# Reordering the start of each attention batch: first head's stack loads, previous batch's output projection and gating, accumulator clear, and value split across SP, PE, ACT and DVE

A Trainium2 kernel in raw Bass, reviewed for correctness before it was run.

## The reference

~~~python
import numpy as np
import jax
import jax.numpy as jnp
def _softmax(x, axis=-1):
    return jax.nn.softmax(x, axis=axis)
def _gelu(x):
    return jax.nn.gelu(x, approximate=True)
def _silu(x):
    return jax.nn.silu(x)
def _sigmoid(x):
    return jax.nn.sigmoid(x)
def _layernorm(x, axis=-1, eps=1e-05):
    m = jnp.mean(x, axis=axis, keepdims=True)
    v = jnp.var(x, axis=axis, keepdims=True)
    return (x - m) / jnp.sqrt(v + eps)
def _scatter_add(tgt, idx, src, axis=0):
    return tgt.at[idx].add(src)
def _segment_sum(src, seg, n):
    return jax.ops.segment_sum(src, seg, n)
kernel_name = 'mk_metaformer_d1_conv_nchw256_r2_97c587'
def setup_inputs(seed: int=0):
    np.random.seed(seed)
    _w = jnp.asarray
    def _rec_inputs():
        import jax
        import jax.numpy as jnp
        _gk = jax.random.key(seed)
        x = -0.0005207 + 1.001 * jax.random.normal(jax.random.fold_in(_gk, 1), (8, 128, 32, 32), jnp.float32)
        return x
    x = _rec_inputs()
    def _L0_conv_setup():
        import jax, jax.numpy as jnp
        import numpy as np
        B, C, H, W = (8, 128, 32, 32)
        HEADS, DH = (8, 32)
        INNER = HEADS * DH
        SCALE = DH ** (-0.5)
        def conv2d(x, w, stride=1, pad=0):
            return jax.lax.conv_general_dilated(x, w, (stride, stride), [(pad, pad), (pad, pad)], dimension_numbers=('NCHW', 'OIHW', 'NCHW'))
        def fixed_pos_emb(h, w):
            half = C // 2
            inv_freq = 1.0 / 10000.0 ** (jnp.arange(0, half, 2, dtype=jnp.float32) / half)
            hs = jnp.linspace(-1.0, 1.0, h)
            ws = jnp.linspace(-1.0, 1.0, w)
            sinu_h = hs[:, None] * inv_freq[None, :]
            sinu_w = ws[:, None] * inv_freq[None, :]
            part_w = jnp.broadcast_to(sinu_w.T[:, None, :], (C // 4, h, w))
            part_h = jnp.broadcast_to(sinu_h.T[:, :, None], (C // 4, h, w))
            sinu = jnp.concatenate([part_w, part_h], axis=0)
            return jnp.concatenate([jnp.sin(sinu), jnp.cos(sinu)], axis=0)[None]
        def rotate_every_two(t):
            t2 = t.reshape(*t.shape[:-1], -1, 2)
            x1, x2 = (t2[..., 0], t2[..., 1])
            return jnp.stack([-x2, x1], axis=-1).reshape(t.shape)
        def rotary_sin_cos(n):
            seq = jnp.linspace(-1.0, 1.0, n)[:, None]
            scales = jnp.logspace(0.0, np.log(5.0) / np.log(2.0), DH // 4, base=2.0).astype(jnp.float32)
            freqs = seq * scales[None, :] * jnp.pi
            xs = jnp.broadcast_to(freqs[:, None, :], (n, n, DH // 4))
            ys = jnp.broadcast_to(freqs[None, :, :], (n, n, DH // 4))
            sin = jnp.concatenate([jnp.sin(xs), jnp.sin(ys)], axis=-1).reshape(n * n, DH // 2)
            cos = jnp.concatenate([jnp.cos(xs), jnp.cos(ys)], axis=-1).reshape(n * n, DH // 2)
            sin = jnp.repeat(sin, 2, axis=-1)[None, None]
            cos = jnp.repeat(cos, 2, axis=-1)[None, None]
            return (sin, cos)
        def split_heads(t):
            return t.reshape(B, HEADS, DH, H * W).transpose(0, 1, 3, 2)
        key = jax.random.key(seed)
        ks = jax.random.split(key, 7)
        x = jax.random.normal(ks[0], (B, C, H, W), dtype=jnp.float32)
        wq = jax.random.normal(ks[1], (INNER, C, 1, 1), dtype=jnp.float32) * 0.05
        wk = jax.random.normal(ks[2], (INNER, C, 3, 3), dtype=jnp.float32) * 0.02
        wv = jax.random.normal(ks[3], (INNER, C, 3, 3), dtype=jnp.float32) * 0.02
        mix = jax.random.normal(ks[4], (HEADS, HEADS), dtype=jnp.float32)
        wo = jax.random.normal(ks[5], (2 * C, INNER, 1, 1), dtype=jnp.float32) * 0.05
        bo = jnp.zeros((2 * C,), dtype=jnp.float32)
        return {'x': x, 'wq': wq, 'wk': wk, 'wv': wv, 'mix': mix, 'wo': wo, 'bo': bo}
    _L0_conv_all = _L0_conv_setup()
    _L0_conv_in = {k: v for k, v in _L0_conv_all.items() if k in ('wq', 'wk', 'wv', 'mix', 'wo', 'bo')}
    del _L0_conv_all
    def _L0_ffn_setup():
        import jax, jax.numpy as jnp
        import numpy as np
        TOP_K = 2
        LN_EPS = 1e-05
        key = jax.random.key(seed)
        ks = jax.random.split(key, 8)
        B, S, D, E, H = (16, 512, 128, 8, 512)
        x = jax.random.normal(ks[0], (B, S, D), dtype=jnp.float32)
        Wr = jax.random.normal(ks[1], (D, E), dtype=jnp.float32) * 0.1
        br = jnp.zeros((E,), dtype=jnp.float32)
        ln_g = jnp.ones((E, D), dtype=jnp.float32)
        ln_b = jnp.zeros((E, D), dtype=jnp.float32)
        W1 = jax.random.normal(ks[2], (E, D, H), dtype=jnp.float32) * (1.0 / np.sqrt(D))
        b1 = jnp.zeros((E, H), dtype=jnp.float32)
        W2 = jax.random.normal(ks[3], (E, H, D), dtype=jnp.float32) * (1.0 / np.sqrt(H))
        b2 = jnp.zeros((E, D), dtype=jnp.float32)
        return {'x': x, 'Wr': Wr, 'br': br, 'ln_g': ln_g, 'ln_b': ln_b, 'W1': W1, 'b1': b1, 'W2': W2, 'b2': b2}
    _L0_ffn_all = _L0_ffn_setup()
    _L0_ffn_in = {k: v for k, v in _L0_ffn_all.items() if k in ('Wr', 'br', 'ln_g', 'ln_b', 'W1', 'b1', 'W2', 'b2')}
    del _L0_ffn_all
    return {'x': x, 'L0_conv_wq': _L0_conv_in['wq'], 'L0_conv_wk': _L0_conv_in['wk'], 'L0_conv_wv': _L0_conv_in['wv'], 'L0_conv_mix': _L0_conv_in['mix'], 'L0_conv_wo': _L0_conv_in['wo'], 'L0_conv_bo': _L0_conv_in['bo'], 'L0_ffn_Wr': _L0_ffn_in['Wr'], 'L0_ffn_br': _L0_ffn_in['br'], 'L0_ffn_ln_g': _L0_ffn_in['ln_g'], 'L0_ffn_ln_b': _L0_ffn_in['ln_b'], 'L0_ffn_W1': _L0_ffn_in['W1'], 'L0_ffn_b1': _L0_ffn_in['b1'], 'L0_ffn_W2': _L0_ffn_in['W2'], 'L0_ffn_b2': _L0_ffn_in['b2']}
def reference(x, L0_conv_wq, L0_conv_wk, L0_conv_wv, L0_conv_mix, L0_conv_wo, L0_conv_bo, L0_ffn_Wr, L0_ffn_br, L0_ffn_ln_g, L0_ffn_ln_b, L0_ffn_W1, L0_ffn_b1, L0_ffn_W2, L0_ffn_b2):
    import jax
    import jax.numpy as jnp
    def _L0_conv_ref(x, wq, wk, wv, mix, wo, bo):
        import jax, jax.numpy as jnp
        import numpy as np
        B, C, H, W = (8, 128, 32, 32)
        HEADS, DH = (8, 32)
        INNER = HEADS * DH
        SCALE = DH ** (-0.5)
        def conv2d(x, w, stride=1, pad=0):
            return jax.lax.conv_general_dilated(x, w, (stride, stride), [(pad, pad), (pad, pad)], dimension_numbers=('NCHW', 'OIHW', 'NCHW'))
        def fixed_pos_emb(h, w):
            half = C // 2
            inv_freq = 1.0 / 10000.0 ** (jnp.arange(0, half, 2, dtype=jnp.float32) / half)
            hs = jnp.linspace(-1.0, 1.0, h)
            ws = jnp.linspace(-1.0, 1.0, w)
            sinu_h = hs[:, None] * inv_freq[None, :]
            sinu_w = ws[:, None] * inv_freq[None, :]
            part_w = jnp.broadcast_to(sinu_w.T[:, None, :], (C // 4, h, w))
            part_h = jnp.broadcast_to(sinu_h.T[:, :, None], (C // 4, h, w))
            sinu = jnp.concatenate([part_w, part_h], axis=0)
            return jnp.concatenate([jnp.sin(sinu), jnp.cos(sinu)], axis=0)[None]
        def rotate_every_two(t):
            t2 = t.reshape(*t.shape[:-1], -1, 2)
            x1, x2 = (t2[..., 0], t2[..., 1])
            return jnp.stack([-x2, x1], axis=-1).reshape(t.shape)
        def rotary_sin_cos(n):
            seq = jnp.linspace(-1.0, 1.0, n)[:, None]
            scales = jnp.logspace(0.0, np.log(5.0) / np.log(2.0), DH // 4, base=2.0).astype(jnp.float32)
            freqs = seq * scales[None, :] * jnp.pi
            xs = jnp.broadcast_to(freqs[:, None, :], (n, n, DH // 4))
            ys = jnp.broadcast_to(freqs[None, :, :], (n, n, DH // 4))
            sin = jnp.concatenate([jnp.sin(xs), jnp.sin(ys)], axis=-1).reshape(n * n, DH // 2)
            cos = jnp.concatenate([jnp.cos(xs), jnp.cos(ys)], axis=-1).reshape(n * n, DH // 2)
            sin = jnp.repeat(sin, 2, axis=-1)[None, None]
            cos = jnp.repeat(cos, 2, axis=-1)[None, None]
            return (sin, cos)
        def split_heads(t):
            return t.reshape(B, HEADS, DH, H * W).transpose(0, 1, 3, 2)
        sinu = fixed_pos_emb(H, W)
        inp = x + 2.0 * sinu
        q = conv2d(inp, wq)
        k = conv2d(inp, wk, 1, 1)
        v = conv2d(inp, wv, 1, 1)
        q, k, v = (split_heads(q), split_heads(k), split_heads(v))
        sin, cos = rotary_sin_cos(H)
        q = q * cos + rotate_every_two(q) * sin
        k = k * cos + rotate_every_two(k) * sin
        dots = jnp.einsum('bhid,bhjd->bhij', q, k) * SCALE
        attn = jax.nn.softmax(dots, axis=-1)
        attn = jnp.einsum('bhij,hg->bgij', attn, mix)
        out = jnp.einsum('bhij,bhjd->bhid', attn, v)
        out = out.transpose(0, 1, 3, 2).reshape(B, INNER, H, W)
        o = conv2d(out, wo) + bo[None, :, None, None]
        a, g = jnp.split(o, 2, axis=1)
        return a * jax.nn.sigmoid(g)
    def _L0_ffn_ref(x, Wr, br, ln_g, ln_b, W1, b1, W2, b2):
        import jax, jax.numpy as jnp
        import numpy as np
        TOP_K = 2
        LN_EPS = 1e-05
        B, S, D = x.shape
        N = B * S
        xt = x.reshape(N, D)
        logits = xt @ Wr + br
        probs = jax.nn.softmax(logits, axis=-1)
        top_p, top_idx = jax.lax.top_k(probs, TOP_K)
        weights = top_p / top_p.sum(axis=-1, keepdims=True)
        mu = xt.mean(axis=-1, keepdims=True)
        var = ((xt - mu) ** 2).mean(axis=-1, keepdims=True)
        xn = (xt - mu) * jax.lax.rsqrt(var + LN_EPS)
        xe = xn[None, :, :] * ln_g[:, None, :] + ln_b[:, None, :]
        h = jax.nn.gelu(jnp.einsum('end,edh->enh', xe, W1) + b1[:, None, :], approximate=False)
        y = jnp.einsum('enh,ehd->end', h, W2) + b2[:, None, :]
        y_tok = jnp.transpose(y, (1, 0, 2))
        sel = jnp.take_along_axis(y_tok, top_idx[:, :, None], axis=1)
        out = (weights[:, :, None] * sel).sum(axis=1)
        return out.reshape(B, S, D)
    def _gn(v, G=32, eps=1e-05):
        B_, C_, H_, W_ = v.shape
        g = v.reshape(B_, G, C_ // G, H_, W_)
        m = jnp.mean(g, axis=(2, 3, 4), keepdims=True)
        s = jnp.var(g, axis=(2, 3, 4), keepdims=True)
        return ((g - m) / jnp.sqrt(s + eps)).reshape(v.shape)
    def _ln_c(v, eps=1e-06):
        m = jnp.mean(v, axis=1, keepdims=True)
        s = jnp.var(v, axis=1, keepdims=True)
        return (v - m) / jnp.sqrt(s + eps)
    def _ln_t(v, eps=1e-05):
        m = jnp.mean(v, axis=-1, keepdims=True)
        s = jnp.var(v, axis=-1, keepdims=True)
        return (v - m) / jnp.sqrt(s + eps)
    def _to_tokens(v):
        B_, C_, H_, W_ = v.shape
        return v.reshape(B_, C_, H_ * W_).transpose(0, 2, 1)
    def _from_tokens(t, like):
        B_, C_, H_, W_ = like.shape
        return t.transpose(0, 2, 1).reshape(B_, C_, H_, W_)
    x = x + _L0_conv_ref(_ln_c(x), L0_conv_wq, L0_conv_wk, L0_conv_wv, L0_conv_mix, L0_conv_wo, L0_conv_bo)
    t = _to_tokens(x)
    t = t + _L0_ffn_ref(_ln_t(t), L0_ffn_Wr, L0_ffn_br, L0_ffn_ln_g, L0_ffn_ln_b, L0_ffn_W1, L0_ffn_b1, L0_ffn_W2, L0_ffn_b2)
    x = _from_tokens(t, x)
    return x
_drawn_inputs = setup_inputs
def setup_inputs(seed=0):
    import zlib
    import numpy as np
    out = dict(_drawn_inputs(seed))
    spreads = {'L0_conv_bo': (0.0, 0.1),
     'L0_ffn_br': (0.0, 0.1),
     'L0_ffn_ln_g': (1.0, 0.2),
     'L0_ffn_ln_b': (0.0, 0.282),
     'L0_ffn_b1': (0.0, 0.275),
     'L0_ffn_b2': (0.0, 0.1)}
    factors = {}
    for name, (base, spread) in spreads.items():
        noise = np.random.default_rng([zlib.crc32(name.encode()), seed]).standard_normal(out[name].shape)
        drawn = base * np.exp(spread * noise) if base else spread * noise
        out[name] = jnp.asarray(drawn.astype(out[name].dtype))
    for name, factor in factors.items():
        out[name] = (out[name] * factor).astype(out[name].dtype)
    return out
~~~

## The kernel before

This version passed the check below.

Parts that the change does not touch are left out, as marked.

~~~python
import numpy as np
import concourse.bass as bass
from concourse import mybir
from contextlib import ExitStack
B, C, IMG = 8, 128, 32
TOK = IMG * IMG
HEADS, DH = 8, 32
INNER = HEADS * DH
TAPS = 9
PAD = IMG + 2
EXP, HID = 8, 512
SCALE = DH ** -0.5
P = 128
NB = 512
QC = 4
QT = TOK // QC
KC = TOK // P
UNITS = HEADS * QC
MROW = 3 * DH
VW = INNER + 2
HK = HID // P
TILES = B * TOK // NB
LO = 32
def wait(eng, sem, count):
    if isinstance(count, int) and count <= 0:
        return
    eng.wait_ge(sem, count)
def build(nc, x, wq, wk, wv, mix, wo, bo, wr, br, ln_g, ln_b, w1, b1, w2, b2,
          pos2, rot_cos, rot_sin, rank, out):
    f32, f32r = mybir.dt.float32, mybir.dt.float32r
    ALU, ACT, AX = mybir.AluOpType, mybir.ActivationFunctionType, mybir.AxisListType.X
    x_d = x.rearrange("b c h w -> b c (h w)")
    out_d = out.rearrange("b c h w -> b c (h w)")
    mid_d = nc.dram_tensor("mid", (B, C, TOK), f32, kind="Internal").ap()
# ... lines 35 to 39 left out
    with ctx:
        attn = ExitStack()
        def sem(name):
            return ctx.enter_context(nc.semaphore(name))
        def keep(name, shape, dt):
            return ctx.enter_context(nc.sbuf_tensor(name, shape, dt))
        def a_sb(name, shape, dt):
            return attn.enter_context(nc.sbuf_tensor(name, shape, dt))
        PV = [ctx.enter_context(nc.psum_tensor(f"PV{i}", [P, NB], f32)) for i in range(2)]
        ST = [ctx.enter_context(nc.psum_tensor(f"ST{i}", [P, 2 * NB], f32)) for i in range(2)]
        MX = ctx.enter_context(nc.psum_tensor("MX", [P, 2 * NB], f32))
# ... lines 51 to 71 left out
        vl = a_sb("vl", [P, KC, INNER], f32r)
        acc = a_sb("acc", [P, KC, INNER], f32)
        cos_sb = a_sb("cos_sb", [P, TOK], f32)
        sin_sb = a_sb("sin_sb", [P, TOK], f32)
# ... lines 76 to 83 left out
        eg = a_sb("eg", [P, NB], f32)
        mix_row = a_sb("mix_row", [1, HEADS * HEADS], f32)
        mix_sb = a_sb("mix_sb", [P, HEADS * HEADS], f32)
        bo_sb = a_sb("bo_sb", [P, 2], f32)
        nbo = a_sb("nbo", [P, 1], f32)
        raw = src[:, :, :, :].rearrange("p a b c -> p (a b c)")
        RAWC = C * TAPS
# ... lines 91 to 146 left out
        H = [ST[k // 2][:, k % 2 * NB:(k % 2 + 1) * NB] for k in range(HK)]
        Y, WB = PV[0][:, :], PV[1][:, :]
# ... lines 149 to 191 left out
        s_acc = sem("s_acc")
        s_tr = sem("s_tr")
        s_ohi = sem("s_ohi")
        s_olo = sem("s_olo")
# ... lines 196 to 230 left out
        t_hl = sem("t_hl")
        t_bc = sem("t_bc")
        t_wb = sem("t_wb")
        t_y = sem("t_y")
        t_yd = sem("t_yd")
        t_ya = sem("t_ya")
        t_out = [sem(f"t_out{i}") for i in range(2)]
        NLINK_R = 12
        def par_of(k):
            k %= 2 * QC
            return k // QC, k % QC, k % 2
        block = ctx.enter_context(nc.Block())
        @block.sync
        def _(sp):
            for w, d in enumerate((wk, wv)):
                for oc in range(2):
                    sp.dma_start(raw_c[w][oc], d.rearrange("o c y x -> o (c y x)")[oc * P:(oc + 1) * P, :]).then_inc(s_wload, 16)
            sp.dma_start(xt[:, :], x_d[0, :, :]).then_inc(s_xt, 16)
            for oc in range(2):
                sp.dma_start(raw_q[oc], wq.rearrange("o c y x -> o (c y x)")[oc * P:(oc + 1) * P, :]).then_inc(s_wload, 16)
                sp.dma_start(raw_o[oc], wo.rearrange("o c y x -> o (c y x)")[oc * P:(oc + 1) * P, :]).then_inc(s_wload, 16)
            sp.dma_start(pos_sb[:, :], pos2).then_inc(s_tload, 16)
            sp.dma_start(cos_sb[:, :], rot_cos).then_inc(s_tload, 16)
            sp.dma_start(sin_sb[:, :], rot_sin).then_inc(s_tload, 16)
            sp.dma_start(mix_row[:, :], mix.rearrange("h g -> (h g)").rearrange("(a n) -> a n", a=1)).then_inc(s_tload, 16)
            sp.dma_start(bo_sb[:, :], bo.rearrange("(a p) -> p a", p=P), allow_slow_non_contiguous=True).then_inc(s_tload, 16)
            def stacks(b, h):
                par, c, r = h % 2, h // 4, h % 4 * DH
                if h == 0:
                    wait(sp, s_rlo, b * 8 + 6)
                wait(sp, s_st, b * 64 + 8 * h - 8)
                for row, part in enumerate((2, 3, 2)):
                    sp.dma_start(f(kst[par][row * DH:(row + 1) * DH, :]), src[r:r + DH, part, c, :]).then_inc(s_stk[par], 16)
                for row, part in enumerate((0, 0, 1)):
                    sp.dma_start(f(qst[par][row * DH:(row + 1) * DH, :]), src[r:r + DH, part, c, :]).then_inc(s_stk[par], 16)
            def store_mid(b, done):
                for hf in range(2):
                    wait(sp, s_gate, done + hf)
                    sp.dma_start(mid_d[b, :, hf * NB:(hf + 1) * NB], xg[:, hf * NB:(hf + 1) * NB]).then_inc(s_mid, 16)
            def batch(b):
                nxt = 1 if isinstance(b, int) else (b + 1) % B
                ready = 1 if isinstance(b, int) else sp.snap(b + 1)
                x_next = x_d[nxt, :, :] if isinstance(b, int) else x_d[sp.snap(nxt), :, :]
                wait(sp, s_xin, ready)
                sp.dma_start(xt[:, :], x_next).then_inc(s_xt, 16)
                if not isinstance(b, int):
                    store_mid(b - 1, sp.snap(b * 2 - 1))
                    wait(sp, s_mid, sp.snap(b * 32))
                sp.dma_start(xg[:, :], x_d[b, :, :]).then_inc(s_xg, 16)
                for h in range(HEADS):
                    stacks(b, h)
            batch(0)
            with sp.Fori(1, B) as b:
                batch(b)
            store_mid(B - 1, 2 * B - 1)
            wait(sp, s_gate, 2 * B)
            sp.dma_start(vec_row[:, 0, :], ln_g).then_inc(t_vec, 16)
            sp.dma_start(vec_row[:, 1, :], ln_b).then_inc(t_vec, 16)
            sp.dma_start(b1_row[:, :], b1.rearrange("e (k p) -> (e k) p", p=P)).then_inc(t_vec, 16)
            sp.dma_start(b2_sb[:, :], b2).then_inc(t_vec, 16)
            sp.dma_start(wr_sb[:, :], wr).then_inc(t_vec, 16)
            sp.dma_start(br_row[:, :], br.rearrange("(a n) -> a n", a=1)).then_inc(t_vec, 16)
            sp.dma_start(rank_row[:, :], rank).then_inc(t_vec, 16)
            sp.dma_start(w1raw[:, :, :], w1.rearrange("e d h -> d e h")).then_inc(t_load, 16)
            sp.dma_start(w2raw, w2.rearrange("e (k p) d -> p e k d", p=P)).then_inc(t_load, 16)
            wait(sp, s_mid, 32 * B)
            def load_tile(it, par):
                sp.dma_start(xm[par][:, :], mid_d[it, :, par * NB:(par + 1) * NB]).then_inc(t_xm[par], 16)
            def store_tile(it, par, added):
                wait(sp, t_ya, added)
                sp.dma_start(out_d[it, :, par * NB:(par + 1) * NB], ya[par][:, :]).then_inc(t_out[par], 16)
            load_tile(0, 0)
            load_tile(0, 1)
            with sp.Fori(0, B - 1) as it:
                added = [sp.snap(it * 16 + 2 + EXP * (par + 1)) for par in range(2)]
                begun = [sp.snap(it * 2 + par + 1) for par in range(2)]
                for par in range(2):
                    wait(sp, t_yi, begun[par])
                    load_tile(it + 1, par)
                    store_tile(it, par, added[par])
            for par in range(2):
                store_tile(B - 1, par, (B - 1) * 16 + 2 + EXP * (par + 1))
            for par in range(2):
                sp.wait_ge(t_out[par], 16 + 16 * B)
        @block.gpsimd
        def _(pool):
            nc.gpsimd.memset(ident[:, :], 0.0).then_inc(s_const, 1)
            pool.wait_ge(s_const, 1)
            nc.gpsimd.affine_select(out=ident[:, :], in_=ident[:, :], compare_op=ALU.not_equal, fill=1.0,
                                    base=0, pattern=[[-1, P]], channel_multiplier=1).then_inc(s_const, 1)
            nc.gpsimd.memset(mean_w[:, :], 1.0 / C).then_inc(s_const, 1)
            nc.gpsimd.memset(mean_c[:, :], 1.0 / C).then_inc(s_const, 1)
            nc.gpsimd.memset(ones_row[:, :], 1.0).then_inc(s_const, 1)
            nc.gpsimd.memset(f(xh[:, :]), 0.0).then_inc(s_const, 1)
            nc.gpsimd.memset(f(xl[:, :]), 0.0).then_inc(s_const, 1)
# ... lines 326 to 328 left out
            def add(n, k, p):
                ic = k % QC * 2 + p
                wait(pool, s_nrm, 2 * n + p + 3)
                wait(pool, s_acc, 2 * n + p + 2)
                nc.gpsimd.tensor_tensor(acc[:, ic, :], acc[:, ic, :], tmp[:, p, :], ALU.add).then_inc(s_acc, 1)
            def rotate(b, g):
                a, s = rot_a[g % 2], rot_s[g % 2]
                wait(pool, s_rf, b * 8 + g + 1)
# ... lines 337 to 339 left out
            with pool.Fori(0, B) as b:
                for g in range(8):
                    rotate(b, g)
                with pool.Fori(0, HEADS // 2) as hp:
                    for k in range(2 * QC):
                        for p in range(2):
# ... lines 346 to 403 left out
        SB = 4
        @block.tensor
        def _(pe):
# ... lines 407 to 421 left out
            pe.wait_ge(s_tload, 16 * 5)
            mm(PV[0][:, 0:HEADS * HEADS], ones_row[:, :], mix_row[:, :], True, True).then_inc(s_mixp, 1)
            def prepare(n, k):
                if not isinstance(n, int) or n > 0:
                    if k < 6:
                        wait(pe, s_red, n * 2 * UNITS + 2 * k - 11)
# ... lines 428 to 457 left out
            img = [t[:, :].rearrange("p (y x) -> p y x", x=PAD) for t in (xh, xl)]
            def conv(b, g, taps=None):
                kind, c, hf = g // 4, g % 4 // 2, g % 2
                if g == 0:
                    wait(pe, s_xin, b + 1)
                if g >= 4 and (taps is None or taps[0] == 0):
                    wait(pe, s_rf, b * 8 + g - 3)
                o = conv_bank(g).rearrange("p (y x) -> p y x", x=IMG)
# ... lines 466 to 476 left out
            def out_transpose(n, hf):
                if hf == 0:
                    wait(pe, s_acc, (n + 1) * 2 * UNITS + 2)
                for c in range(2):
                    if hf == 1:
                        wait(pe, s_olo, n * 4 + c + 1)
                    for j in range(4):
                        last = nc.tensor.transpose(PV[c][:, j * P:(j + 1) * P],
                                                   acc[:, 4 * hf + j, c * P:(c + 1) * P], ident[:, :])
                    last.then_inc(s_tr, 1)
            def out_project(n, hf):
                wait(pe, s_olo, n * 4 + 2 * hf + 2)
# ... lines 489 to 515 left out
            def max_row(n, k):
# ... lines 517 to 519 left out
                last.then_inc(s_mt, 1)
            def scores(n, k, p):
                st, q, _ = par_of(k)
                if p == 0:
                    wait(pe, s_mrow, n + 1)
                wait(pe, s_ex, 2 * n + p - 1)
                for j in range(4):
                    jc = 4 * p + j
                    last = mm(ST[p][:, j * QT:(j + 1) * QT], kst[st][:, jc * P:(jc + 1) * P],
                              qst[st][:, q * QT:(q + 1) * QT], True, True)
                last.then_inc(s_st, 1)
            def values(n, k, p, jcs):
                e = k % 2
                for jc in jcs:
                    if jc == 0:
                        wait(pe, s_nrm, 2 * n + p + 1)
                    if p == 0 and jc % 4 == 0:
                        wait(pe, s_lo, 2 * n + jc // 4 + 1)
                    hi, lo = (t[:, e, jc, p * P:(p + 1) * P] for t in (Eh, El))
                    mm(PV[p][:, 0:VW], lo, vh[:, jc, :], jc == 0, False)
                    mm(PV[p][:, 0:INNER], hi, vl[:, jc, :], False, False)
                    last = mm(PV[p][:, 0:VW], hi, vh[:, jc, :], False, jc == KC - 1)
                if KC - 1 in jcs:
                    last.then_inc(s_pv, 1)
            def pair(n0, stk_next, last=False, b=None):
                for k in range(2 * QC):
                    n = n0 + k
                    head = stk_next[(k + 2) // QC] if (k + 2) % QC == 0 else None
                    for p in range(2):
                        values(n, k, p, range(0, 2))
                        if p == 0 and not (last and k == 7):
                            max_row(n + 1, k + 1)
                        if last and p == 1:
                            if 2 <= k <= 6:
                                prepare(b + 1, k)
                        values(n, k, p, range(2, 4))
                        if not (last and k == 7):
                            scores(n + 1, k + 1, p)
                        if not (last and k >= 6):
                            if last and p == 1:
                                prepared(b + 1, k)
                            max_scores(n + 2, k + 2, p, head)
                        values(n, k, p, range(4, KC))
            def batch(b):
                prev = None if isinstance(b, int) else b - 1
                n = b * UNITS
                for g in range(5):
                    conv(b, g)
                if prev is not None:
                    out_transpose(prev, 0)
                conv(b, 5)
                if prev is not None:
                    out_project(prev, 0)
                    out_transpose(prev, 1)
                conv(b, 6)
                if prev is not None:
                    out_project(prev, 1)
                conv(b, 7)
                conv(b, 8)
                max_scores(n, 0, 0, b * 384 + 96)
                conv(b, 9)
                v_transpose(b, 0)
                max_scores(n, 0, 1)
                conv(b, 10)
                v_transpose(b, 1)
                max_row(n, 0)
                conv(b, 11, range(0, 5))
                max_scores(n + 1, 1, 0)
                scores(n, 0, 0)
                conv(b, 11, range(5, TAPS))
                v_transpose(b, 2)
                max_scores(n + 1, 1, 1)
                v_transpose(b, 3)
                wait(pe, s_vlo, b * 4 + 4)
                scores(n, 0, 1)
                with pe.Fori(0, HEADS // 2 - 1) as hp:
                    pair(n + hp * 8, [None, b * 384 + hp * 96 + 96, b * 384 + hp * 96 + 192])
                pair(n + UNITS - 8, [None, b * 384 + 384, None], True, b)
            pe.wait_ge(s_negid, 1)
            for k in range(2, 7):
                prepare(0, k)
            batch(0)
            with pe.Fori(1, B) as b:
                batch(b)
            for hf in range(2):
                out_transpose(B - 1, hf)
                out_project(B - 1, hf)
            pe.wait_ge(s_gate, 2 * B)
            pe.wait_ge(t_vec, 16 * 7)
            for i in range(2):
                nc.tensor.transpose(PV[0][:, i * EXP:(i + 1) * EXP], vec_row[:, i, :], ident[0:EXP, 0:EXP])
            nc.tensor.transpose(PV[0][:, 32:64], b1_row[:, :], ident[0:EXP * HK, 0:EXP * HK])
            mm(PV[0][:, 64:64 + EXP], ones_row[:, :], br_row[:, :], True, True)
            mm(PV[0][:, 80:80 + EXP], ones_row[:, :], rank_row[:, :], True, True).then_inc(t_col, 1)
            pe.wait_ge(t_load, 32)
            pe.wait_ge(t_colv, 1)
            for e in range(EXP):
                for k in range(HK):
                    c = e * HK + k
                    last = mm(PV[1][:, c:c + 1], w1raw[:, e, k * P:(k + 1) * P], vec_col[:, 1, e:e + 1], True, True)
            last.then_inc(t_lnb, 1)
            def mean1(it, par):
                wait(pe, t_xm[par], (it + 1) * 16)
                wait(pe, t_whl, it * 2 + par)
                mm(PR, mean_w[:, :], xm[par][:, :], True, True).then_inc(t_m1, 1)
            def token_mean(signal):
                for j in range(R4):
                    last = mm(PR[:, 2 * j:2 * j + 2], fs[:, j * P:(j + 1) * P], mean_c[:, :], True, True)
                last.then_inc(signal, 1)
            def token_spread(signal):
                for j in range(R4):
                    last = mm(PR[:, j * P:(j + 1) * P], frs[:, 1, j:j + 1].to_broadcast([P, P]), ident[:, :], True, True)
                last.then_inc(signal, 1)
            def var1(t):
                wait(pe, t_q1, t + 1)
                token_mean(t_v1)
            def spread1(t):
                wait(pe, t_r1, t + 1)
                token_spread(t_b1)
            def mean2(t):
# ... lines 640 to 725 left out
        def _(act):
# ... lines 727 to 736 left out
            def input_hi(n):
                wait(act, s_xn, 3 * n + 3)
                inner = xh[:, :].rearrange("p (y x) -> p y x", x=PAD)[:, 1:IMG + 1, 1:IMG + 1]
                copy(inner, ln_x.rearrange("p (y x) -> p y x", x=IMG)).then_inc(s_xhi, 1)
            def rot_hi(b, g):
                kind, c, hf = g // 4, g % 4 // 2, g % 2
                wait(act, s_rr, b * 8 + g + 1)
                copy(src[:, 2 * kind, c, hf * NB:(hf + 1) * NB].bitcast(f32r), rot_a[g % 2]).then_inc(s_rhi, 1)
            def out_hi(n, hf):
                for c in range(2):
                    wait(act, s_tr, n * 4 + 2 * hf + c + 1)
                    if hf == 1:
                        wait(act, s_wo, n * 2 + 1)
                    copy(oh[:, c, :], PV[c][:, :]).then_inc(s_ohi, 1)
            def gate_exp(n, hf):
                wait(act, s_wo, n * 2 + hf + 1)
                if hf == 1:
                    wait(act, s_gate, n * 2 + 1)
                copy(eg[:, :], MX[:, NB:2 * NB], ACT.Exp, bias=nbo[:, 0:1], scale=-1.0).then_inc(s_eg, 1)
            def v_copy(b, g):
                wait(act, s_cv, b * 12 + 8 + g + 1)
                if g >= 2:
                    wait(act, s_vT, b * 4 + g - 1)
                copy(vt[g % 2][:, :], conv_bank(g)).then_inc(s_vt, 1)
            def v_hi(b, g):
                c, hf = g // 2, g % 2
                wait(act, s_vT, b * 4 + g + 1)
                copy(vh[:, 4 * hf:4 * hf + 4, c * P:(c + 1) * P],
                     PV[g % 2][:, :].rearrange("p (j o) -> p j o", o=P)).then_inc(s_vhi, 1)
            def row_copy(n, k):
                st, q, _ = par_of(k)
                wait(act, s_mt, n + 1)
                copy(qst[st][MROW:MROW + 1, q * QT:(q + 1) * QT], MX[MROW:MROW + 1, 0:QT]).then_inc(s_mrow, 1)
            def exps(n, k, p):
                wait(act, s_st, 2 * n + p + 1)
                copy(Eh[:, k % 2, 4 * p:4 * p + 4, :].rearrange("p a b -> p (a b)"), ST[p][:, :], ACT.Exp, scale=SCALE)
                wait(act, s_lo, 2 * n + p - 1)
                copy(E32[:, p, :], ST[p][:, :], ACT.Exp, scale=SCALE).then_inc(s_ex, 1)
            def pair(n0, last=False, b=None):
                for k in range(2 * QC):
                    if not (last and k == 7):
                        row_copy(n0 + k + 1, k + 1)
                        for p in range(2):
                            exps(n0 + k + 1, k + 1, p)
                        if last and k == 3:
                            square(b + 1)
                    else:
                        input_hi(b + 1)
            def batch(b):
                prev = None if isinstance(b, int) else b - 1
                for g in range(5):
                    rot_hi(b, g)
                if prev is not None:
                    out_hi(prev, 0)
                rot_hi(b, 5)
                if prev is not None:
                    gate_exp(prev, 0)
                    out_hi(prev, 1)
                rot_hi(b, 6)
                if prev is not None:
                    gate_exp(prev, 1)
                rot_hi(b, 7)
                v_copy(b, 0)
                v_copy(b, 1)
                v_hi(b, 0)
                v_copy(b, 2)
                v_hi(b, 1)
                row_copy(b * UNITS, 0)
                exps(b * UNITS, 0, 0)
                v_copy(b, 3)
                v_hi(b, 2)
                v_hi(b, 3)
                exps(b * UNITS, 0, 1)
                with act.Fori(0, HEADS // 2 - 1) as hp:
                    pair(b * UNITS + hp * 8)
                pair(b * UNITS + UNITS - 8, True, b)
            act.wait_ge(s_mix, 2)
            square(0)
            input_hi(0)
            batch(0)
            with act.Fori(1, B) as b:
                batch(b)
            for hf in range(2):
                out_hi(B - 1, hf)
                gate_exp(B - 1, hf)
            act.wait_ge(s_gate, 2 * B)
            act.wait_ge(t_cst, 3)
            copy(sel[:, :, :], sel32[:, :, :]).then_inc(t_sel, 1)
            act.wait_ge(t_load, 32)
            copy(w2h[:, :, :, :], w2raw).then_inc(t_whi, 1)
            act.wait_ge(t_scale, 1)
            copy(w1h[:, :, :], w1raw[:, :, :]).then_inc(t_whi, 1)
            def input_hi2(t, par):
                wait(act, t_xn, t + 1)
                copy(xnh[par][:, :], fc[:, :]).then_inc(t_xnh, 1)
            def route_copy(t, par):
                wait(act, t_wT, t + 1)
                copy(wst[par][0:EXP, :], PR[0:EXP, :]).then_inc(t_w32, 1)
                copy(wt32[:, :], PR[0:EXP, :]).then_inc(t_w32, 1)
            def gelus(s, e):
                i = e % 2
                for k in range(HK):
                    wait(act, t_h, 4 * s + k + 1)
                    copy(h32[:, i, k, :], H[k], ACT.Gelu, bias=b1_col[:, e * HK + k:e * HK + k + 1]).then_inc(t_gl, 1)
# ... lines 841 to 848 left out
            def tile(it, par, more):
                t = it * 2 + par
                for e in range(EXP):
                    s = it * 16 + par * EXP + e
                    if e < EXP - 1 or more:
                        gelus(s + 1, (e + 1) % EXP)
                        spread_copy(s + 1, (e + 1) % EXP)
                    if more and e == 5:
                        input_hi2(t + 1, 1 - par)
                    if more and e == 6:
                        route_copy(t + 1, 1 - par)
            input_hi2(0, 0)
# ... lines 861 to 869 left out
            tile(B - 1, 1, False)
        @block.vector
        def _(dve):
            tt, ts, stt = nc.vector.tensor_tensor, nc.vector.tensor_scalar, nc.vector.scalar_tensor_tensor
            for i in range(2):
                nc.vector.memset(f(kst[i][MROW:MROW + 1, :]), 1.0).then_inc(s_ones, 1)
            for g, (hi, lo, srcs) in enumerate(setup):
                dve.wait_ge(s_wThi, g + 1)
                tt(lo, conv_bank(g)[:, 0:len(srcs) * P].rearrange("p (a o) -> p a o", o=P), f(hi), ALU.subtract).then_inc(s_wTlo, 1)
            dve.wait_ge(s_mixp, 1)
            nc.vector.tensor_copy(mix_sb[:, :], PV[0][:, 0:HEADS * HEADS]).then_inc(s_mix, 1)
            ts(nbo[:, :], bo_sb[:, 1:2], -1.0, None, ALU.mult).then_inc(s_mix, 1)
            nc.vector.memset(acc[:, :, :], 0.0).then_inc(s_nrm, 2)
            def rsqrt(v, y, t, variance, eps, chain, base, done):
                i32 = mybir.dt.int32
# ... lines 885 to 912 left out
            swap = [i ^ 1 for i in range(32)]
            def rotate(b, g):
                hf, bank = g % 2, conv_bank(g)
                wait(dve, s_cv, b * 12 + g + 1)
                if g >= 2:
                    wait(dve, s_rlo, b * 8 + g - 1)
                tt(rot_a[g % 2], bank, cos_sb[:, hf * NB:(hf + 1) * NB], ALU.mult)
                nc.vector.stream_shuffle(rot_s[g % 2], bank, swap).then_inc(s_rf, 1)
            def rot_lo(b, g):
                kind, c, hf = g // 4, g % 4 // 2, g % 2
                cols = slice(hf * NB, (hf + 1) * NB)
                wait(dve, s_rhi, b * 8 + g + 1)
                tt(src[:, 2 * kind + 1, c, cols].bitcast(f32r), rot_a[g % 2], src[:, 2 * kind, c, cols],
                   ALU.subtract).then_inc(s_rlo, 1)
            def out_lo(n, hf):
                for c in range(2):
                    wait(dve, s_ohi, n * 4 + 2 * hf + c + 1)
                    tt(ol[:, c, :], PV[c][:, :], f(oh[:, c, :]), ALU.subtract).then_inc(s_olo, 1)
            def gate(n, hf):
# ... lines 932 to 935 left out
                wait(dve, s_gch, base + 1)
                nc.vector.reciprocal(eg[:, :], eg[:, :]).then_inc(s_gch, 1)
                wait(dve, s_gch, base + 2)
                stt(eg[:, :], MX[:, 0:NB], bo_sb[:, 0:1], eg[:, :], ALU.add, ALU.mult).then_inc(s_gch, 1)
                wait(dve, s_gch, base + 3)
                wait(dve, s_xg, n * 16 + 16)
                tt(xg[:, cols], xg[:, cols], eg[:, :], ALU.add).then_inc(s_gate, 1)
            def v_lo(b, g):
                c, hf = g // 2, g % 2
                at = (slice(None), slice(4 * hf, 4 * hf + 4), slice(c * P, (c + 1) * P))
                wait(dve, s_vhi, b * 4 + g + 1)
                tt(vl[at], PV[g % 2][:, :].rearrange("p (j o) -> p j o", o=P), f(vh[at]), ALU.subtract).then_inc(s_vlo, 1)
            def take_max(n, k, p):
                wait(dve, s_mx, 2 * n + p + 1)
                nc.vector.tensor_reduce(mcol[:, k % 2, p, MROW:MROW + 1], MX[:, :], AX, ALU.max).then_inc(s_red, 1)
            def exp_lo(n, k, p):
                wait(dve, s_ex, 2 * n + p + 1)
                at = (slice(None), k % 2, slice(4 * p, 4 * p + 4), slice(None))
                tt(El[at].rearrange("p a b -> p (a b)"), E32[:, p, :], f(Eh[at]).rearrange("p a b -> p (a b)"),
                   ALU.subtract).then_inc(s_lo, 1)
            def normalise(n, k, p, head):
                wait(dve, s_pv, 2 * n + p + 1)
                nc.vector.reciprocal(rl[:, p:p + 1], PV[p][:, INNER:INNER + 1]).then_inc(s_rl, 1)
                m = mix_sb[:, bass.ds(head * HEADS, HEADS)].rearrange("p (g a) -> p g a", a=1).to_broadcast([P, HEADS, DH])
                wait(dve, s_rl, 2 * n + p + 1)
                wait(dve, s_acc, 2 * n + p + 1)
                stt(tmp[:, p, :].rearrange("p (g d) -> p g d", d=DH), PV[p][:, 0:INNER].rearrange("p (g d) -> p g d", d=DH),
                    rl[:, p:p + 1], m, ALU.mult, ALU.mult).then_inc(s_nrm, 1)
            def pair(n0, h0, last=False, b=None):
                for k in range(2 * QC):
                    n, head = n0 + k, h0 + k // QC
                    for p in range(2):
                        if not (last and k >= 6):
                            take_max(n + 2, k + 2, p)
                        if last and k == 7:
                            if p == 0:
                                prepare(b + 1, 7)
                            else:
                                input_lo(b + 1)
                        normalise(n, k, p, head)
                        if not (last and k == 7):
                            exp_lo(n + 1, k + 1, p)
                        if last and 2 <= k <= 6 and p == 0:
                            prepare(b + 1, k)
            def batch(b):
                prev = None if isinstance(b, int) else b - 1
                n = b * UNITS
                rotate(b, 0)
                for g in range(1, 5):
                    rotate(b, g)
                    rot_lo(b, g - 1)
                if prev is not None:
                    out_lo(prev, 0)
                rotate(b, 5)
                rot_lo(b, 4)
                rot_lo(b, 5)
                if prev is not None:
                    gate(prev, 0)
                    out_lo(prev, 1)
                rotate(b, 6)
                rot_lo(b, 6)
                if prev is not None:
                    gate(prev, 1)
                    wait(dve, s_tr, prev * 4 + 4)
                    nc.vector.memset(acc[:, :, :], 0.0)
                rotate(b, 7)
                rot_lo(b, 7)
                take_max(n, 0, 0)
                v_lo(b, 0)
                take_max(n, 0, 1)
                v_lo(b, 1)
                take_max(n + 1, 1, 0)
                exp_lo(n, 0, 0)
                v_lo(b, 2)
                take_max(n + 1, 1, 1)
                v_lo(b, 3)
                exp_lo(n, 0, 1)
                with dve.Fori(0, HEADS // 2 - 1) as hp:
                    pair(n + hp * 8, hp * 2)
                pair(n + UNITS - 8, HEADS - 2, True, b)
            dve.wait_ge(s_tload, 16 * 5)
            for k in range(2, 8):
                prepare(0, k)
            input_lo(0)
            batch(0)
            with dve.Fori(1, B) as b:
                batch(b)
            for hf in range(2):
                out_lo(B - 1, hf)
                gate(B - 1, hf)
            dve.wait_ge(s_gate, 2 * B)
            dve.wait_ge(t_col, 1)
            nc.vector.tensor_copy(vec_col[:, :, :].rearrange("p a e -> p (a e)"), PV[0][:, 0:2 * EXP])
            nc.vector.tensor_copy(br_sb[:, :], PV[0][:, 64:64 + EXP])
            nc.vector.tensor_copy(rank_sb[:, :], PV[0][:, 80:80 + EXP])
            nc.vector.tensor_copy(b1_col[:, :], PV[0][:, 32:64]).then_inc(t_colv, 1)
            dve.wait_ge(t_lnb, 1)
            dve.wait_ge(t_colv, 1)
            tt(b1_col[:, :], PV[1][:, 0:EXP * HK], b1_col[:, :], ALU.add).then_inc(t_colv, 1)
            for e in range(EXP):
                last = ts(w1raw[:, e, :], w1raw[:, e, :], vec_col[:, 0, e:e + 1], None, ALU.mult)
            last.then_inc(t_scale, 1)
            dve.wait_ge(t_whi, 1)
            tt(w2l[:, :, :, :], w2raw, f(w2h[:, :, :, :]), ALU.subtract).then_inc(t_wlo, 1)
            dve.wait_ge(t_whi, 2)
            tt(w1l[:, :, :], w1raw[:, :, :], f(w1h[:, :, :]), ALU.subtract).then_inc(t_wlo, 1)
            def centre1(t, par):
                wait(dve, t_m1, t + 1)
                tt(fc[:, :], xm[par][:, :], PR, ALU.subtract).then_inc(t_c1, 1)
            def rstd1(t):
                wait(dve, t_v1, t + 1)
                rsqrt(frs[:, 0, :], frs[:, 1, :], frs[:, 2, :], PR[:, 0:2 * R4:2], 1e-5, t_rsq, t * 20, t_r1)
            def norm1(t):
                wait(dve, t_b1, t + 1)
                tt(fa[:, :], fc[:, :], PR, ALU.mult).then_inc(t_a, 1)
            def centre2(t):
                wait(dve, t_m2, t + 1)
                wait(dve, t_a, t + 1)
                tt(fc[:, :], fa[:, :], PR, ALU.subtract).then_inc(t_c2, 1)
            def rstd2(t):
                wait(dve, t_v2, t + 1)
# ... lines 1057 to 1075 left out
            def top2(t):
                link = Links(t)
                link(tt(lg[all3], LG.rearrange("p (a e) -> p a e", e=EXP), br_b, ALU.add))
                link(nc.vector.tensor_reduce(r_m[:, 0, :], lg[all3], AX, ALU.max))
                tt(r_d[all3], lg[all3], over(r_m[:, 0, :]), ALU.subtract).then_inc(t_d, 1)
                link(tt(r_c[all3], lg[all3], over(r_m[:, 0, :]), ALU.is_equal))
                link(tt(r_c[all3], r_c[all3], rank_b, ALU.mult))
                link(nc.vector.tensor_reduce(r_m[:, 1, :], r_c[all3], AX, ALU.max))
                link(tt(r_o1[all3], r_c[all3], over(r_m[:, 1, :]), ALU.is_equal))
                link(stt(r_l2[all3], r_o1[all3], -3.0e38, lg[all3], ALU.mult, ALU.add))
                link(nc.vector.tensor_reduce(r_m[:, 2, :], r_l2[all3], AX, ALU.max))
                link(tt(r_c[all3], r_l2[all3], over(r_m[:, 2, :]), ALU.is_equal))
                link(tt(r_c[all3], r_c[all3], rank_b, ALU.mult))
                link(nc.vector.tensor_reduce(r_m[:, 3, :], r_c[all3], AX, ALU.max))
                link(tt(r_o2[all3], r_c[all3], over(r_m[:, 3, :]), ALU.is_equal))
                assert link.n == NLINK_R
            t_wc = sem("t_wc")
            def weigh(t):
# ... lines 1094 to 1097 left out
                dve.wait_ge(t_wc, t * 4 + 2)
                nc.vector.tensor_reduce(r_m[:, 4, :], r_e[all3], AX, ALU.add).then_inc(t_wc, 1)
                dve.wait_ge(t_wc, t * 4 + 3)
                nc.vector.reciprocal(r_m[:, 5, :], r_m[:, 4, :]).then_inc(t_wc, 1)
                dve.wait_ge(t_wc, t * 4 + 4)
                tt(r_w[all3], r_e[all3], over(r_m[:, 5, :]), ALU.mult).then_inc(t_w, 1)
# ... lines 1104 to 1110 left out
            def gelu_lo(s, e):
# ... lines 1112 to 1115 left out
                wait(dve, t_gl, 4 * s + 4)
                nc.vector.tensor_copy(pairs[5], pairs[4]).then_inc(t_hh1, 1)
                wait(dve, t_hh1, s + 1)
                tt(pairs[3], pairs[4], f(pairs[5]), ALU.subtract).then_inc(t_hl, 1)
# ... lines 1120 to 1124 left out
            def tile(it, par, more):
                t = it * 2 + par
                for e in range(EXP):
                    s = it * 16 + par * EXP + e
                    if more and e == 6:
                        split2(t + 1, 1 - par)
                    if e < EXP - 1 or more:
# ... lines 1132 to 1163 left out
            start_sum(0, 0)
            nc.vector.memset(rl2 := ty[1][:, 0:1], 0.0).then_inc(t_yd, 1)
            gelu_lo(0, 0)
            with dve.Fori(0, B - 1) as it:
# ... lines 1168 to 1171 left out
_INS = ["x", "L0_conv_wq", "L0_conv_wk", "L0_conv_wv", "L0_conv_mix", "L0_conv_wo", "L0_conv_bo",
        "L0_ffn_Wr", "L0_ffn_br", "L0_ffn_ln_g", "L0_ffn_ln_b", "L0_ffn_W1", "L0_ffn_b1", "L0_ffn_W2", "L0_ffn_b2"]
def position_tables():
# ... lines 1175 to 1192 left out
    return [np.ascontiguousarray(t, dtype=one) for t in (
        pos2, np.tile(cos, (P // DH, 1)), np.tile(sin * sign, (P // DH, 1)), rank)]
def kernel(**inputs):
# ... lines 1196 to 1200 left out
    def give(name, a):
        arrays[name] = a
        args.append(nc.dram_tensor(name, a.shape, _mybir.dt.from_np(a.dtype), kind="ExternalInput").ap())
# ... lines 1204 to 1207 left out
    args.append(nc.dram_tensor("out_0_dram", (B, C, IMG, IMG), _mybir.dt.float32, kind="ExternalOutput").ap())
# ... lines 1209 to 1212 left out
~~~

## The change

The change shortens the hand-over between image batches. Head 0's stacked q/k copies are issued as soon as their rotated halves exist, ahead of the previous batch's mid stores and the xg reload. The previous batch's output transposes and the first half's projection and gating move earlier among the convolutions, so ACT and DVE fill gaps there, and `acc` is cleared as soon as its last transpose is done. At the end of the ramp, `scores(n, 0, 1)` no longer waits for the value residuals, and `v_lo(b, 3)` runs before the last ramp `take_max`.

~~~diff
--- before.py
+++ after.py
@@ -272,13 +272,14 @@
                 ready = 1 if isinstance(b, int) else sp.snap(b + 1)
                 x_next = x_d[nxt, :, :] if isinstance(b, int) else x_d[sp.snap(nxt), :, :]
                 wait(sp, s_xin, ready)
                 sp.dma_start(xt[:, :], x_next).then_inc(s_xt, 16)
+                stacks(b, 0)
                 if not isinstance(b, int):
                     store_mid(b - 1, sp.snap(b * 2 - 1))
                     wait(sp, s_mid, sp.snap(b * 32))
                 sp.dma_start(xg[:, :], x_d[b, :, :]).then_inc(s_xg, 16)
-                for h in range(HEADS):
+                for h in range(1, HEADS):
                     stacks(b, h)
             batch(0)
             with sp.Fori(1, B) as b:
                 batch(b)
@@ -562,16 +563,17 @@
                         values(n, k, p, range(4, KC))
             def batch(b):
                 prev = None if isinstance(b, int) else b - 1
                 n = b * UNITS
-                for g in range(5):
+                for g in range(4):
                     conv(b, g)
                 if prev is not None:
                     out_transpose(prev, 0)
-                conv(b, 5)
+                conv(b, 4)
                 if prev is not None:
                     out_project(prev, 0)
                     out_transpose(prev, 1)
+                conv(b, 5)
                 conv(b, 6)
                 if prev is not None:
                     out_project(prev, 1)
                 conv(b, 7)
@@ -589,10 +591,10 @@
                 conv(b, 11, range(5, TAPS))
                 v_transpose(b, 2)
                 max_scores(n + 1, 1, 1)
                 v_transpose(b, 3)
+                scores(n, 0, 1)
                 wait(pe, s_vlo, b * 4 + 4)
-                scores(n, 0, 1)
                 with pe.Fori(0, HEADS // 2 - 1) as hp:
                     pair(n + hp * 8, [None, b * 384 + hp * 96 + 96, b * 384 + hp * 96 + 192])
                 pair(n + UNITS - 8, [None, b * 384 + 384, None], True, b)
             pe.wait_ge(s_negid, 1)
@@ -783,17 +785,19 @@
                     else:
                         input_hi(b + 1)
             def batch(b):
                 prev = None if isinstance(b, int) else b - 1
-                for g in range(5):
+                for g in range(2):
                     rot_hi(b, g)
                 if prev is not None:
                     out_hi(prev, 0)
-                rot_hi(b, 5)
+                rot_hi(b, 2)
+                rot_hi(b, 3)
                 if prev is not None:
                     gate_exp(prev, 0)
                     out_hi(prev, 1)
-                rot_hi(b, 6)
+                for g in range(4, 7):
+                    rot_hi(b, g)
                 if prev is not None:
                     gate_exp(prev, 1)
                 rot_hi(b, 7)
                 v_copy(b, 0)
@@ -980,25 +984,27 @@
             def batch(b):
                 prev = None if isinstance(b, int) else b - 1
                 n = b * UNITS
                 rotate(b, 0)
-                for g in range(1, 5):
+                for g in range(1, 4):
                     rotate(b, g)
                     rot_lo(b, g - 1)
-                if prev is not None:
-                    out_lo(prev, 0)
-                rotate(b, 5)
-                rot_lo(b, 4)
-                rot_lo(b, 5)
+                    if g == 2 and prev is not None:
+                        out_lo(prev, 0)
+                rot_lo(b, 3)
+                rotate(b, 4)
                 if prev is not None:
                     gate(prev, 0)
                     out_lo(prev, 1)
+                    wait(dve, s_tr, prev * 4 + 4)
+                    nc.vector.memset(acc[:, :, :], 0.0)
+                rot_lo(b, 4)
+                rotate(b, 5)
+                rot_lo(b, 5)
                 rotate(b, 6)
                 rot_lo(b, 6)
                 if prev is not None:
                     gate(prev, 1)
-                    wait(dve, s_tr, prev * 4 + 4)
-                    nc.vector.memset(acc[:, :, :], 0.0)
                 rotate(b, 7)
                 rot_lo(b, 7)
                 take_max(n, 0, 0)
                 v_lo(b, 0)
@@ -1006,10 +1012,10 @@
                 v_lo(b, 1)
                 take_max(n + 1, 1, 0)
                 exp_lo(n, 0, 0)
                 v_lo(b, 2)
+                v_lo(b, 3)
                 take_max(n + 1, 1, 1)
-                v_lo(b, 3)
                 exp_lo(n, 0, 1)
                 with dve.Fori(0, HEADS // 2 - 1) as hp:
                     pair(n + hp * 8, hp * 2)
                 pair(n + UNITS - 8, HEADS - 2, True, b)
~~~

## The check

The check is the build for the chip, then a run in the instruction-level simulator with its race detector on. The run must end, and the outputs must be finite and agree with the reference within bounds. The ways it can end:

A. it passes
B. a data race: two accesses to the same memory (SBUF, PSUM or DRAM) that nothing orders, a PSUM bank conflict among them
C. a semaphore race: a wait that different increments can meet, or an increment or clear that is not ordered with a wait and can change what the wait sees
D. deadlock or hang: instructions wait on each other for ever, whether the build finds the cycle, the simulator stops, or the run times out
E. NaN or inf turns up in an output or on the way
F. wrong values: finite, but they differ from the reference by more than the check allows
G. a read of memory that was never written or still holds another tile's data, or an access out of bounds
H. the build refuses the kernel: no space, an operand or instruction that the hardware rules do not allow, or a check of the builder such as low-precision accumulation
I. the chip stops the program with an error

## The review, before the run

**Cross-engine order for b ≥ 1 (deadlock).**
- DVE's `out_lo(prev, 0)`, after `rot_lo(b, 1)`, needs ACT's `out_hi(prev, 0)`. That follows `rot_hi` 0 and 1 and needs `out_transpose(prev, 0)`. PE reaches it after convs 0–3, which have no `s_rf` wait.
- `rotate(b, 4)` needs conv 4, which needs only `s_rf >= b*8+1`.
- `gate(prev, 0)` needs `out_project(prev, 0)`, which needs `s_olo >= prev*4+2`, already posted.
- `out_lo(prev, 1)` needs `out_hi(prev, 1)`, which sits before `rot_hi(b, 4)`. `rotate(b, 5)` needs conv 5, which follows `out_transpose(prev, 1)`.
- `gate(prev, 1)` needs `out_project(prev, 1)`, after conv 6. `rotate(b, 7)` needs conv 7. No cycle was found.
- SP now blocks on `s_rlo >= b*8+6` before `store_mid`. Nothing up to `rot_lo(b, 5)` needs those stores or the new xg load.

**rot_a/rot_s reuse.** `rotate(g)` waits for `s_rlo >= b*8+g-1`. The new order has posted `rot_lo(g-2)` each time. Safe.

**acc.** The memset still follows `wait(dve, s_tr, prev * 4 + 4)`, so both transposes have read it. Pool's next adds wait on `s_nrm` from later DVE work. Safe.

**PV, oh, ol.** `out_transpose(prev, 1)` waits on `s_olo`. `out_hi(prev, 1)` waits on `s_wo`. `out_project(prev, 1)` needs `s_olo >= prev*4+4`, which follows `gate(prev, 0)` on DVE, so the first half of the MX reuse is covered.

**ST[1].** `scores(n, 0, 1)` now precedes the `s_vlo` wait. `v_transpose(b, 2)` and `(b, 3)` come before it and consume the `vt` copies of convs 10 and 11, so the banks should be free. The `s_vlo` wait still precedes all `values` calls.

**v_lo(b, 3) earlier.** It needs `v_transpose(b, 3)`, which follows `max_scores(n+1, 1, 1)` on PE. That needs `take_max(n+1, 1, 0)`, already done on DVE. No cycle.

**kst/qst and src.** Head 0 waits for `s_st >= b*64-8`, so head 6 of the previous batch has finished with parity 0. It reads only c=0, written by g = 0, 1, 4, 5, so `s_rlo >= b*8+6` suffices. `s_stk[0]` still gains 96 per stack and 384 per batch.

**MX at the batch boundary: least trust.** `gate_exp(prev, 1)` reads `MX[:, NB:2 * NB]` on ACT. `gate(prev, 1)` reads `MX[:, 0:NB]` on DVE. PE then overwrites MX in `max_scores(n, 0, 0, b * 384 + 96)` after conv 8.

Before the change, the stack count carried the ordering. SP waited for `s_gate` up to 2b in `store_mid`, waited for `s_mid`, and only then issued `stacks(b, 0)`. Reaching `s_stk[0] >= b*384+96` therefore proved that `gate(prev, 1)` was over.

Now `stacks(b, 0)` is issued first, and the count proves only `s_rlo >= b*8+6`, i.e. `rot_lo(b, 5)`. On DVE, `gate(prev, 1)` comes after `rot_lo(b, 6)`. On ACT, `gate_exp(prev, 1)` comes after `rot_hi(b, 6)`.

Another visible PE bound, conv 8's `s_rf >= b*8+5`, proves only `rotate(b, 4)`. A `take_max` count for n = b*32 would already be met by the previous batch. For b=1, the unit-32 max matmuls have no visible order against batch 0's second gate.

Convs 7 and 8 probably give the gate enough time, so values may come out right. A happens-before detector would still report it. The Trainium skill's PSUM page also treats a PE write beside a reader in one bank and quadrant as a collision.

The body of `max_scores` is left out. An `s_gate` wait there would close this. It receives a unit index rather than b, and `batch` on PE shows no such wait.

**Numerics and shapes.** Operands and arithmetic are unchanged. Batch 0 has no `prev` and stays consistent.

Chances: A 0.27, B 0.64, C 0.02, D 0.03, E 0.01, F 0.02, G 0.005, H 0.003, I 0.002.

Forecast: B.

## The result

The version failed with a data race.

~~~text
PsumBankConflict: PSUM bank conflict (core 0): PE WRITE(MX) and the earlier Activation READ(MX) both use PSUM bank 7, partitions 0-31, and nothing orders them: the earlier instruction is Activation instruction #209 and engine PE is only synchronized with Activation instructions through #207. Two engines may not access one 2048-byte PSUM bank within the same 32-partition quadrant at the same time, reads included and whether or not their bytes overlap (here partitions 0-127 on Activation and 0-127 on PE): the bank is one single-ported RAM per partition and the hardware does not arbitrate. On trn2 the NEFF runs to completion and NRT reports TRAINIUM_NC_ERROR_TYPE_PSUM_COLLISION (NRT_EXEC_COMPLETED_WITH_ERR, code 1004), a colliding read can return corrupted data and a colliding Activation or DVE write is mostly dropped; measured for every pairing of a PE write, an Activation read or write and a DVE read or write in one block, clean across quadrants and across banks. Order the two with a semaphore wait, or put them on different banks. (neuron-cc's scheduler fences such pairs, in a pass concourse does not run; Tile serializes the accesses to each PSUM bank.)
Prior Instruction I-6116 : ACT Activation wait:S[s_gate]>=R[Activation_tmp_6086] out=[dt.float32@eg_set:[[512, 128], [1, 512]]] in=[dt.float32@MX_set+512:[[1024, 128], [1, 512]], dt.float32@nbo_set:[[1, 128], [1, 1]], -1, 0] func=ActivationFunctionType.Exp  update:S[s_eg]++1
Current Instruction I-2590 :  PE Matmult out=[dt.float32@MX_set+512:[[1024, 128], [1, 512]]] in=[dt.float32r@kst0_set+512:[[1024, 96], [1, 512]], dt.float32r@qst0_set:[[1024, 96], [1, 128]]] start_tensor_calc=True stop_tensor_calc=True tile_size=(128, 128) tile_position=(0, 0)  update:S[s_mx]++1
~~~

## The repair

A later version passed the same check. Against the failing version:

~~~diff
--- before.py
+++ after.py
@@ -536,19 +536,21 @@
                         wait(pe, s_nrm, 2 * n + p + 1)
                     if p == 0 and jc % 4 == 0:
                         wait(pe, s_lo, 2 * n + jc // 4 + 1)
                     hi, lo = (t[:, e, jc, p * P:(p + 1) * P] for t in (Eh, El))
                     mm(PV[p][:, 0:VW], lo, vh[:, jc, :], jc == 0, False)
                     mm(PV[p][:, 0:INNER], hi, vl[:, jc, :], False, False)
                     last = mm(PV[p][:, 0:VW], hi, vh[:, jc, :], False, jc == KC - 1)
                 if KC - 1 in jcs:
                     last.then_inc(s_pv, 1)
-            def pair(n0, stk_next, last=False, b=None):
+            def pair(n0, stk_next, last=False, b=None, split=None):
+                if split is not None:
+                    wait(pe, s_vlo, split)
                 for k in range(2 * QC):
                     n = n0 + k
                     head = stk_next[(k + 2) // QC] if (k + 2) % QC == 0 else None
                     for p in range(2):
                         values(n, k, p, range(0, 2))
                         if p == 0 and not (last and k == 7):
                             max_row(n + 1, k + 1)
                         if last and p == 1:
                             if 2 <= k <= 6:
@@ -572,36 +574,37 @@
                 if prev is not None:
                     out_project(prev, 0)
                     out_transpose(prev, 1)
                 conv(b, 5)
                 conv(b, 6)
                 if prev is not None:
                     out_project(prev, 1)
                 conv(b, 7)
                 conv(b, 8)
+                if prev is not None:
+                    wait(pe, s_gate, b * 2)
                 max_scores(n, 0, 0, b * 384 + 96)
                 conv(b, 9)
                 v_transpose(b, 0)
                 max_scores(n, 0, 1)
                 conv(b, 10)
                 v_transpose(b, 1)
                 max_row(n, 0)
                 conv(b, 11, range(0, 5))
                 max_scores(n + 1, 1, 0)
                 scores(n, 0, 0)
                 conv(b, 11, range(5, TAPS))
                 v_transpose(b, 2)
                 max_scores(n + 1, 1, 1)
                 v_transpose(b, 3)
                 scores(n, 0, 1)
-                wait(pe, s_vlo, b * 4 + 4)
                 with pe.Fori(0, HEADS // 2 - 1) as hp:
-                    pair(n + hp * 8, [None, b * 384 + hp * 96 + 96, b * 384 + hp * 96 + 192])
+                    pair(n + hp * 8, [None, b * 384 + hp * 96 + 96, b * 384 + hp * 96 + 192], split=b * 4 + 4)
                 pair(n + UNITS - 8, [None, b * 384 + 384, None], True, b)
             pe.wait_ge(s_negid, 1)
             for k in range(2, 7):
                 prepare(0, k)
             batch(0)
             with pe.Fori(1, B) as b:
                 batch(b)
             for hf in range(2):
                 out_transpose(B - 1, hf)
~~~

## Which parts matter

Each of these was run through the same check:

- only the part of the repair at lines 545 to 545 (from `def pair(n0, stk_next, last=False, b=None):`) of the failing version: failed with a data race, as before
- only the part of the repair at lines 581 to 581 (from `max_scores(n, 0, 0, b * 384 + 96)`) of the failing version: passed the check

## Why

The fault is a lost ordering on `MX` at the start of every batch with a predecessor.

**The two parties.** `gate_exp(prev, 1)` on ACT reads `MX[:, NB:2 * NB]`. The instruction in the message is an Exp from `MX_set+512` into `eg`, with `nbo` as bias and a wait on `s_gate`. Only the `hf == 1` call has that wait, so it is the second half's gate. The other party is a PE matmul from `kst0_set+512` and the first 128 columns of `qst0` into `MX_set+512`, incrementing `s_mx`. That fits `max_scores(n, 0, 0, b * 384 + 96)`, issued after `conv(b, 8)`. The tool places `MX_set+512` in bank 7.

**What ordered them before.** Each `stacks` call makes six DMAs of 16, so 96. Four heads per parity give 384 per batch. Hence `b * 384 + 96` is the completion of head 0's stack.

In the passing version SP reached that stack only after `store_mid(b - 1, sp.snap(b * 2 - 1))`, which waits for `s_gate` at 2b-1 and then 2b, and after the `s_mid` wait. `s_gate` reaches 2b only when `gate(prev, 1)` has finished on DVE. The stack count therefore also proved that the gate was done with `MX`.

**What the change removed.** The line `stacks(b, 0)` now stands before `store_mid`. After the `s_xin` wait, head 0's stack then waits only for `s_rlo` at `b * 8 + 6` and for `s_st` of the previous batch. `s_rlo` at `b * 8 + 6` proves `rot_lo(b, 5)` and, through `s_rhi`, `rot_hi(b, 5)`.

ACT's order is `rot_hi(b, 5)`, `rot_hi(b, 6)`, `gate_exp(prev, 1)`. If each of these calls counts as one Activation instruction, they are #207, #208 and #209. That matches "only synchronized with Activation instructions through #207".

The other visible PE waits before the call also stop short: conv 8's `s_rf` at `b * 8 + 5` proves `rotate(b, 4)` on DVE, and the `s_olo` wait of `out_project(prev, 1)` proves `out_lo(prev, 1)`, both ahead of `gate(prev, 1)`. The second gate did not move relative to `rot_hi(b, 6)` and `rot_lo(b, 6)`. By the code, the SP line alone took the ordering away.

**What repairs it.** The runs of parts decide. The lines before `max_scores(n, 0, 0, b * 384 + 96)` passed alone:

`if prev is not None:` / `wait(pe, s_gate, b * 2)`

Each `gate` adds one to `s_gate`, so 2b is the end of `gate(prev, 1)`. Its `stt` read of `MX[:, 0:NB]` comes before that, in the `s_gch` chain. It also works on the `eg` that `gate_exp` writes, so the ACT read is covered too. Its `s_eg` wait presumably lies in the lines left out. This is a real order restored directly on PE, not a silenced check. Batch 0 has no previous gate and needs none.

The part at line 545, which gives `pair` the `split` argument and its `s_vlo` wait, failed alone with the race as before. That wait comes after the `max_scores(n, 0, 0, b * 384 + 96)` call of its batch and has nothing to do with the fault. Since the gate wait alone passed, the other reorderings of convs, projections, `acc` clear and `v_lo` also stand under this check.

**What is not settled.** The tool stopped at bank 7. Whether PE's write to `MX[:, 0:NB]` also came before DVE's gate read in the simulated run is not shown. The body of `max_scores` is left out, so its stack wait is inferred from the argument. Moving `stacks(b, 0)` back behind the `s_mid` wait should also restore the order (not run).

## On a chip

It can do harm if the two accesses overlap in time: the Trainium skill's PSUM page says that a TensorE write beside a ScalarE read in one bank and quadrant raises `PSUM_COLLISION` (status 1004) and that the colliding read returns wrong data. By the code, PE could also overwrite gate values before they are read, since nothing orders the two. Whether the timing on a chip would bring them together was not measured.

## The review in hindsight

The review was right, on cause and letter. The deciding step was to ask what the stack count had proved before: "Reaching `s_stk[0] >= b*384+96` therefore proved that `gate(prev, 1)` was over." It then worked out what the count proves now, `rot_lo(b, 5)`. Finally it placed `gate_exp(prev, 1)` after `rot_hi(b, 6)`, beyond that bound. The tool's #207 and #209 fit this count.

It also checked another visible PE bound, conv 8's `s_rf` wait, and found it too early. It proposed an `s_gate` wait as what would close the gap; the repair adds one just before the call.

One remark stayed without support: "Convs 7 and 8 probably give the gate enough time". No cycle count was made for it. The message shows only that the ACT read preceded that one matmul, and says nothing of DVE's read of the other half. The review did not rest its forecast on this remark.

## What to carry to other kernels

When a DMA issue is moved ahead of waits on its queue, list everything its completion count used to prove to other engines, not only what the DMA itself needs. A consumer waiting on that count may have relied on those skipped waits to reuse a quite different buffer, here the PSUM tensor `MX`. After the move, compute the newest instruction of each engine that the count still proves and compare it with the last access by another engine, read or write, to every buffer and PSUM bank the consumer touches. Where it falls short and no other wait covers the gap, a wait directly on the consuming engine is one repair.
